# A change to a kernel

A Trainium2 kernel in raw Bass. Each change is traced through the code before it is run; then its result is given, and at the end why.

## The inputs

From the reference program:

~~~python
kernel_name = 'mk_seq_postln_d1_jaxref_r8_bf8b39'
~~~

The reference program's inputs, by name, type and shape:

~~~text
L0_attn_batch: float32 [16, 256, 128]
L0_attn_Wq: float32 [128, 128]
L0_attn_Wk: float32 [128, 128]
L0_attn_Wv: float32 [128, 128]
L0_attn_Wo: float32 [128, 128]
L0_attn_omega: float32 [128, 64]
L0_attn_W1: float32 [128, 512]
L0_attn_b1: float32 [512]
L0_attn_W2: float32 [512, 128]
L0_attn_b2: float32 [128]
L0_attn_gamma: float32 [128]
L0_attn_beta: float32 [128]
L0_ffn_router_w1: float32 [128, 128]
L0_ffn_router_w2: float32 [128, 16]
L0_ffn_w1: float32 [16, 128, 256]
L0_ffn_w2: float32 [16, 128, 256]
L0_ffn_w3: float32 [16, 256, 128]
~~~

## The kernel

This version passes the check below. Parts that the changes do not touch are left out, as marked.

~~~python
from contextlib import ExitStack
import concourse.bass as bass
from concourse import mybir
ALU = mybir.AluOpType
ACT = mybir.ActivationFunctionType
AX = mybir.AxisListType
F32 = mybir.dt.float32
F32R = mybir.dt.float32r
BF16 = mybir.dt.bfloat16
I32 = mybir.dt.int32
U32 = mybir.dt.uint32
ds = bass.ds
P = 128
INNER_EPS = 1e6
FEAT_EPS = 1e-6
LN_EPS = 1e-5
WEIGHT_EPS = 1e-9
def post_ln_block(nc, x, Wq, Wk, Wv, Wo, omega, W1, b1, W2, b2, gamma, beta,
                  router_w1, router_w2, w1, w2, w3, logits, out):
    B, S, D = x.shape
    M, DH = omega.shape
    H = D // DH
    FF = W1.shape[1]
    FC = FF // P
    E, _, EF = w1.shape
    EC = EF // P
    HID = router_w1.shape[1]
    T = S // P
    CAP = 2 * S // E
    G = B * E // P
    BG = B // G
    EQ = P // CAP
    CH = E // EQ
    SLOTS = E * CAP
    ES = B * CAP
    NF = 2 * H
    assert D == P and M == P and T == 2 and H == 2 and S == 256 and HID == P
    assert SLOTS == 512 and ES == 512 and B % 2 == 0 and E % EQ == 0 and G == 2
    SCALE = float(DH) ** -0.25
    FEAT_SCALE = float(M) ** -0.5
    with ExitStack() as ctx:
        early = ctx.enter_context(ExitStack())
        def sb(name, shape, dt=F32, stack=ctx):
            return stack.enter_context(nc.sbuf_tensor(name, shape, dt))
        def eb(name, shape, dt=F32):
            return sb(name, shape, dt, early)
        def sem(name):
            return ctx.enter_context(nc.semaphore(name))
        bank = [ctx.enter_context(nc.psum_tensor(f"bank{n}", [P, 2, 512], F32)) for n in range(4)]
        def ps(n):
            return bank[n // 2][:, n % 2, :]
# ... lines 52 to 88 left out
        mask = eb("mask", [P, T * H, P])
# ... lines 90 to 115 left out
        diag = eb("diag", [P, H * T, P])
# ... lines 117 to 122 left out
        zT_h = eb("zT_h", [P, S], F32R)
        zT_l = eb("zT_l", [P, S], F32R)
        reluT = eb("reluT", [P, FC, S])
        resid = [eb(f"resid{k}", [P, S]) for k in range(2)]
        y2 = [eb(f"y2{k}", [P, T, D]) for k in range(2)]
        x2s = [eb(f"x2s{k}", [P, T, D]) for k in range(2)]
        rw1 = eb("rw1", [P, HID])
        rw2 = eb("rw2", [P, E])
        x2T = eb("x2T", [P, S])
        enz = eb("enz", [P, S])
        enz1 = eb("enz1", [P, S])
        sigm = eb("sigm", [P, S])
        silu = eb("silu", [P, S])
        lgs = [eb(f"lgs{k}", [E, S]) for k in range(2)]
        early.close()
        wh = [sb(f"wh{k}", [P, 2, EF], F32R) for k in range(2)]
        wl = [sb(f"wl{k}", [P, 2, EF], F32R) for k in range(2)]
        tokens = [sb(f"tokens{k}", [P, SLOTS], BF16) for k in range(2)]
        hot = [sb(f"hot{k}", [P, T, SLOTS], F32R) for k in range(2)]
# ... lines 142 to 165 left out
        s_negmax = sem("s_negmax"); s_exp0 = sem("s_exp0"); s_exp = sem("s_exp")
        s_v = sem("s_v"); s_vs = sem("s_vs")
        s_ft0 = sem("s_ft0"); s_ft1 = sem("s_ft1"); s_feat = sem("s_feat")
        s_sc = sem("s_sc"); s_diag = sem("s_diag"); s_cross = sem("s_cross")
        s_av = sem("s_av"); s_den = sem("s_den"); s_rden = sem("s_rden"); s_y1 = sem("s_y1")
        s_y = sem("s_y"); s_st = sem("s_st"); s_mv = sem("s_mv")
        s_ve = sem("s_ve"); s_rstd = sem("s_rstd"); s_zhat = sem("s_zhat")
        s_zt = sem("s_zt"); s_zTh = sem("s_zTh"); s_zTl = sem("s_zTl")
        s_f1a = sem("s_f1a"); s_f1b = sem("s_f1b"); s_relu = sem("s_relu")
        s_f2 = sem("s_f2"); s_resid = sem("s_resid"); s_y2 = sem("s_y2")
        s_st2 = sem("s_st2"); s_mv2 = sem("s_mv2"); s_ve2 = sem("s_ve2"); s_rstd2 = sem("s_rstd2")
        s_x2 = sem("s_x2"); s_x2cp = sem("s_x2cp"); s_x2t = sem("s_x2t"); s_x2T = sem("s_x2T")
        s_hid = sem("s_hid"); s_enz = sem("s_enz"); s_enz1 = sem("s_enz1"); s_sigm = sem("s_sigm")
        s_silu = sem("s_silu"); s_lgp = sem("s_lgp"); s_lgs = sem("s_lgs")
        s_lst = [sem(f"s_lst{k}") for k in range(2)]
        s_lg = [sem(f"s_lg{g}") for g in range(G)]
        s_top = [sem(f"s_top{g}") for g in range(G)]
        s_texp = sem("s_texp"); s_lists = sem("s_lists"); s_tpe = sem("s_tpe"); s_maps = sem("s_maps")
        s_bc = sem("s_bc"); s_tokens = sem("s_tokens"); s_hot = sem("s_hot"); s_x2h = sem("s_x2h"); s_x2l = sem("s_x2l")
        s_g = sem("s_g"); s_xgh = sem("s_xgh"); s_xgl = sem("s_xgl")
        s_ew = [sem(f"s_ew{j}") for j in range(EQ)]
        s_wh = sem("s_wh"); s_wl = sem("s_wl")
# ... lines 188 to 193 left out
        def after(eng, s, n):
            if isinstance(n, int) and n < 0:
                return
            eng.wait_ge(s, n + 1)
        def live(n, count):
            return not isinstance(n, int) or 0 <= n < count
        def pipeline(eng, body, count, before, behind, turn=2, lo=4):
            hi = (count - before) // turn * turn
            for i in range(-before, lo):
                body(i, i // turn, i % turn)
            with eng.Fori(lo // turn, hi // turn) as h:
                for k in range(turn):
                    body(h * turn + k, h, k)
            for i in range(hi, count + behind):
                body(i, i // turn, i % turn)
        CHOICE = (B - 2) // 2 * 2 + 1
        block = ctx.enter_context(nc.Block())
        @block.sync
        def _(sp):
            x_t = x.rearrange("b (t p) d -> b p t d", p=P)
            def fixed(n):
                return n if isinstance(n, int) else sp.snap(n)
            for h in range(H):
                sp.dma_start(om_raw[:, h, :], omega).then_inc(s_ld_feat, 16)
            sp.dma_start(w_raw[:, 0, :], Wq).then_inc(s_ld_feat, 16)
            sp.dma_start(w_raw[:, 1, :], Wk).then_inc(s_ld_feat, 16)
            sp.dma_start(wf1[:], W1).then_inc(s_ld_f1, 16)
            with nc.allow_non_contiguous_dma(reason="bias and scale vectors as columns"):
                sp.dma_start(b1c[:], b1.rearrange("(c p) -> p c", p=P)).then_inc(s_ld_f1, 16)
                sp.dma_start(gam[:], gamma.rearrange("(p a) -> p a", a=1)).then_inc(s_ld_f1, 16)
                sp.dma_start(bet[:], beta.rearrange("(p a) -> p a", a=1)).then_inc(s_ld_f1, 16)
            for t in range(T):
                sp.dma_start(x_all[:, :, t * D:(t + 1) * D],
                             x[:, t * P:(t + 1) * P, :].rearrange("b p d -> p b d")).then_inc(s_x_all, 16)
            def load_expert(e, k):
                e = ds(fixed(e), 1)
                sp.dma_start(wgv[k][:, 0, :], w1[e].rearrange("e d f -> d (e f)")).then_inc(s_ew[k], 16)
                sp.dma_start(wgv[k][:, 1, :], w2[e].rearrange("e d f -> d (e f)")).then_inc(s_ew[k], 16)
                sp.dma_start(wdn[k][:], w3[e].rearrange("e (c p) d -> p (e c) d", p=P)).then_inc(s_ew[k], 16)
            def loads(i, k):
                done = fixed(i + (-1))
                sp.wait_ge(s_xt, done)
                sp.dma_start(xs[k][:], x[ds(i, 1)].rearrange("b (t p) d -> p (b t) d", p=P)).then_inc(s_xs[k], 16)
            def stores(b, k):
                done = fixed(b + 1)
                sp.wait_ge(s_lgs, done)
                sp.dma_start(logits[ds(b, 1)].rearrange("b e s -> (b e) s"), lgs[k][:]).then_inc(s_lst[k], 16)
            def rows(g):
                for k in range(2):
                    sp.wait_ge(s_lst[k], 16 * (g + 1) * (BG // 2))
                sp.dma_start(lg[:, g, :], logits[g * BG:(g + 1) * BG].rearrange("b e s -> (b e) s")).then_inc(s_lg[g], 16)
            LAG = 7
            for i in range(2, LAG + 1):
                loads(i, i % 2)
                if i == LAG:
                    stores(0, 0)
            with sp.Fori((LAG + 1) // 2, B // 2) as h:
                for k in range(2):
                    loads(sp.snap(h * 2 + k), k)
                    stores(sp.snap(h * 2 + (k - LAG)), 1 - k)
            for j in range(EQ):
                load_expert(j, j)
            for b in range(B - LAG, B):
                stores(b, b % 2)
                if b == B - LAG:
                    rows(0)
            rows(1)
            def regroup(c, j):
                k = j % 2
                chunk, done = ds(fixed(c + 0), 1), fixed(c * EQ + (j + 1))
                sp.wait_ge(s_ys, done)
                for r in range(EQ):
                    sp.dma_start(y_all[CAP * j:CAP * (j + 1), chunk, :, r, :].rearrange("p c q d -> p (c q) d"),
                                 ys[k][CAP * r:CAP * (r + 1), :, :]).then_inc(s_perm[k], 16)
            with sp.Fori(0, CH - 1) as c:
# ... lines 269 to 273 left out
            with sp.Fori(0, B // 2) as h:
                for k in range(2):
                    b, done = sp.snap(h * 2 + k), sp.snap(h * 2 + (k + 1))
                    sp.wait_ge(s_fin, done)
                    sp.dma_start(out[ds(b, 1)].rearrange("b (t p) d -> p (b t) d", p=P), outs[k][:]).then_inc(s_out[k], 16)
            for k in range(2):
                sp.wait_ge(s_out[k], 16 * (B // 2))
        @block.gpsimd
        def _(pool):
            pool.memset(ident[:], 0.0).then_inc(s_const, 1)
            pool.memset(mask[:], 1.0).then_inc(s_const, 1)
            pool.memset(minus_half[:], -0.5).then_inc(s_const, 1)
            pool.memset(inner_eps[:], INNER_EPS).then_inc(s_const, 1)
# ... lines 287 to 296 left out
            def inv_std(i, s_var, s_eps, s_done, q, eps):
                after(pool, s_var, i)
                pool.tensor_tensor(ve[q][:], mv[q][:, :, 1], eps[:], ALU.add).then_inc(s_eps, 1)
                after(pool, s_eps, i)
                pool.tensor_tensor(rstd[q][:], ve[q][:], minus_half[:], ALU.pow).then_inc(s_done, 1)
            def layer(i, h, k):
                if live(i, B):
                    if isinstance(i, int) and i == 0:
                        pool.wait_ge(s_ld_f2, 16 * (1 + T))
                        pool.wait_ge(s_x_all, 16 * T)
                    after(pool, s_y2, i - 2)
                    pool.tensor_tensor(resid[k][:].unsqueeze(1), x_all[:, ds(i, 1), :],
                                       b2r[:].rearrange("p t d -> p (t d)").unsqueeze(1), ALU.add).then_inc(s_resid, 1)
                if live(i - 2, B):
                    n = i - 2
                    after(pool, s_x2, n)
                    pool.tensor_copy(x2_all[:, ds(n, 1), :],
                                     x2s[k][:].rearrange("p t d -> p (t d)").unsqueeze(1)).then_inc(s_x2cp, 1)
                if live(i, B):
                    after(pool, s_zhat, i - 1)
                    inv_std(i, s_mv, s_ve, s_rstd, 2, inner_eps)
                if live(i - 1, B):
                    after(pool, s_x2, i - 3)
                    inv_std(i - 1, s_mv2, s_ve2, s_rstd2, 1 - k, ln_eps)
            pipeline(pool, layer, B, 2, 2)
            def gather(i, h, k):
                if live(i, B):
                    after(pool, s_x2h, i)
                    after(pool, s_g, i - 2)
                    pool.tensor_tensor(x2l[k][:].rearrange("p t d -> p (t d)").unsqueeze(1), x2_all[:, ds(i, 1), :],
                                       x2h[k][:].bitcast(F32).rearrange("p t d -> p (t d)").unsqueeze(1),
                                       ALU.subtract).then_inc(s_x2l, 1)
            pipeline(pool, gather, B, 0, 0)
            def expert(e, h, j):
                if live(e, E):
                    after(pool, s_wh, e)
                    after(pool, s_gv1, e - 2)
                    pool.tensor_tensor(wl[j % 2][:], wgv[j][:], wh[j % 2][:].bitcast(F32), ALU.subtract).then_inc(s_wl, 1)
            pipeline(pool, expert, E, 0, 0, EQ)
            def scatter(i, h, k):
                if live(i, B):
                    after(pool, s_fin, i - 2)
                    inv_std(i, s_mv3, s_ve3, s_rstd3, k, ln_eps)
            pipeline(pool, scatter, B, 0, 0)
        @block.scalar
        def _(act):
# ... lines 343 to 345 left out
            act.dma_start(wo[:], Wo).then_inc(s_ld_vo, 16)
            act.dma_start(xs[1][:], x_t[1]).then_inc(s_xs[1], 16)
            act.dma_start(wf2[:], W2.rearrange("(c p) d -> p c d", p=P)).then_inc(s_ld_f2, 16)
            for t in range(T):
                act.dma_start(b2r[:, t, :], b2.rearrange("(a d) -> a d", a=1).to_broadcast([P, D])).then_inc(s_ld_f2, 16)
            act.dma_start(rw1[:], router_w1).then_inc(s_ld_r, 16)
            act.dma_start(rw2[:], router_w2).then_inc(s_ld_r, 16)
            def high_part(j, k):
                act.activation(wh[k][:], wgv[j][:], ACT.Copy).then_inc(s_wh, 1)
            def exps(i, t):
                for f in range(NF):
                    n = t * NF + f
                    op = act.activation(feat[:, n, :], ps(t)[:, f * M:(f + 1) * M], ACT.Exp, bias=negmax[:, n:n + 1])
                op.then_inc((s_exp0, s_exp)[t], 1)
            def layer(i, h, k):
                if live(i, B):
                    after(act, s_ft0, i)
                    act.activation(featT[:, 0:H, :].rearrange("p f s -> p (f s)"), ps(2), ACT.Copy, bias=FEAT_EPS, scale=FEAT_SCALE)
                    after(act, s_ft1, i)
                    act.activation(featT[:, H:, :].rearrange("p f s -> p (f s)"), ps(3), ACT.Copy, bias=FEAT_EPS,
                                   scale=FEAT_SCALE).then_inc(s_feat, 1)
                if live(i - 3, B):
                    after(act, s_x2t, i - 3)
                    act.activation(x2T[:], ps(5)[:, 0:S], ACT.Copy).then_inc(s_x2T, 1)
                if live(i - 1, B):
                    after(act, s_zt, i - 1)
                    act.activation(zT_h[:], ps(7)[:, 0:S], ACT.Copy).then_inc(s_zTh, 1)
                if live(i + 1, B):
                    after(act, s_v, i + 1)
                    act.activation(vs[1 - k][:, :, :, 0:D], ps(6).rearrange("p (t h d) -> p t h d", t=T, h=H),
                                   ACT.Copy).then_inc(s_vs, 1)
                    after(act, s_negmax, i + 1)
                    exps(i + 1, 0)
                if live(i, B):
                    after(act, s_sc, i)
                    act.activation(cross[:].rearrange("p h s -> p (h s)"), ps(5)[:, 0:H * P], ACT.Copy).then_inc(s_cross, 1)
                if live(i + 1, B):
                    exps(i + 1, 1)
                if live(i - 1, B):
                    if isinstance(i, int) and i == 1:
                        act.wait_ge(s_f1_ev, 3)
                    for c in range(FC):
                        if c % 2 == 0:
                            after(act, (s_f1a, s_f1b)[c // 2], i - 1)
                        op = act.activation(reluT[:, c, :], ps(2 + c // 2)[:, c % 2 * S:(c % 2 + 1) * S], ACT.Relu,
                                            bias=b1s[:, c:c + 1])
                    op.then_inc(s_relu, 1)
                if live(i - 3, B):
                    after(act, s_hid, i - 3)
                    act.activation(enz[:], ps(6)[:, 0:S], ACT.Exp, scale=-1.0).then_inc(s_enz, 1)
                if live(i + 2, B):
                    after(act, s_xt, i + 2)
                    act.activation(xT_h[:], ps(0)[:, 0:S], ACT.Copy).then_inc(s_xTh, 1)
                if live(i - 3, B):
                    after(act, s_lgp, i - 3)
                    if not isinstance(i, int) or i >= 5:
                        act.wait_ge(s_lst[1 - k], h * 16 + (16 * k - 32))
                    act.activation(lgs[1 - k][:], ps(6)[0:E, 0:S], ACT.Copy).then_inc(s_lgs, 1)
                if isinstance(i, int) and i == CHOICE:
                    row_exps(0)
            def row_exps(g):
                act.wait_ge(s_top[g], 1)
                act.activation(lg[:, g, :], lg[:, g, :], ACT.Exp, bias=nmx[:, g:g + 1],
                               accum_out=ssum[:, g:g + 1]).then_inc(s_texp, 1)
            pipeline(act, layer, B, 2, 3, lo=6)
            row_exps(1)
            for e in range(2):
                act.wait_ge(s_ew[e], 48)
                high_part(e, e)
            def gather(i, h, k):
                if live(i, B):
                    after(act, s_g, i - 2)
                    act.activation(x2h[k][:].rearrange("p t d -> p (t d)").unsqueeze(1), x2_all[:, ds(i, 1), :],
                                   ACT.Copy).then_inc(s_x2h, 1)
                    after(act, s_bc, i)
                    after(act, s_hot, i - 2)
                    act.activation(tokens[k][:], ps(k), ACT.Copy).then_inc(s_tokens, 1)
                if live(i - 1, B):
                    after(act, s_g, i - 1)
                    act.activation(xgh[:, :, ds(i - 1, 1), :].rearrange("p e b c -> p (e b) c"),
                                   ps(3 - k).rearrange("p (e c) -> p e c", e=E), ACT.Copy).then_inc(s_xgh, 1)
            act.wait_ge(s_x2cp, B)
            pipeline(act, gather, B, 0, 1)
            def expert(e, h, j):
                k = j % 2
                if live(e, E) and not (isinstance(e, int) and e < 2):
                    act.wait_ge(s_ew[j], 48 * (h + 1) if isinstance(e, int) else h * 48 + 48)
                    after(act, s_gv1, e - 2)
                    high_part(j, k)
# ... lines 435 to 438 left out
                if live(e - 2, E):
                    after(act, s_yp, e - 2)
                    if not isinstance(e, int) or e >= 4:
                        act.wait_ge(s_perm[k], h * (32 * EQ) + (j // 2 - 1) * (16 * EQ))
                    act.activation(ys[k][:].rearrange("p q d -> p (q d)"), ps(4 + k), ACT.Copy).then_inc(s_ys, 1)
                if live(e - 1, E):
                    after(act, s_gv1, e - 1)
# ... lines 446 to 448 left out
            def scatter(i, h, k):
                if live(i, B):
                    after(act, s_c, i - 2)
                    for c in range(CH // 2):
                        op = act.activation(away[k][:, c, :], iota[:], ACT.Abs, bias=minus_tok[:, ds(i * CH + (CH // 2 + c), 1)])
                    op.then_inc(s_away, 1)
                    after(act, s_away, i)
                    for c in range(CH // 2):
                        col = ds(i * CH + (CH // 2 + c), 1)
                        op = act.activation(cold[k][:, CH // 2 + c, :], away[k][:, c, :], ACT.Relu, bias=slot_w[:, col],
                                            scale=minus_w[:, col])
                    op.then_inc(s_cold2, 1)
            pipeline(act, scatter, B, 0, 0)
        @block.vector
        def _(dve):
# ... lines 464 to 466 left out
            dve.tensor_reduce(m16[:], ident[:].rearrange("p (b e) -> p e b", e=E), AX.X, ALU.add).then_inc(s_sel, 1)
            dve.tensor_reduce(b8[:], ident[:].rearrange("p (b e) -> p b e", e=E), AX.X, ALU.add).then_inc(s_sel, 1)
            dve.tensor_copy(iota[:], iota_i[:]).then_inc(s_sel, 1)
            dve.tensor_copy(tok[:], tok_i[:]).then_inc(s_sel, 1)
# ... lines 471 to 477 left out
            def split(n, h, w_part):
                return w_part[:].rearrange("p (n h m) -> p n h m", n=n, h=H)[:, :, h, :]
            for h in range(H):
                dve.tensor_scalar(split(2, h, wfeat_h), ps(1 + h)[:, 0:2 * M].rearrange("p (n m) -> p n m", n=2), SCALE, None,
                                  ALU.mult).then_inc(s_prep_ev, 1)
            dve.wait_ge(s_prep_ev, 2 + H)
            for h in range(H):
                dve.scalar_tensor_tensor(split(2, h, wfeat_l), ps(1 + h)[:, 0:2 * M].rearrange("p (n m) -> p n m", n=2), SCALE,
                                         split(2, h, wfeat_h).bitcast(F32), ALU.mult, ALU.subtract).then_inc(s_prep_ev, 1)
            dve.wait_ge(s_vo_pe, 1)
            dve.tensor_copy(wT[:, 2], ps(3)[:, 0:D]).then_inc(s_vo_ev, 1)
# ... lines 489 to 492 left out
            for h in range(H):
                dve.tensor_tensor(wvo_l[:, h * D:(h + 1) * D], ps(4 + h)[:, 0:D], wvo_h[:, h * D:(h + 1) * D].bitcast(F32),
                                  ALU.subtract).then_inc(s_vo_ev, 1)
            def ffn_weights():
                dve.wait_ge(s_ld_f1, 16 * 4)
                dve.tensor_scalar(wf1_h[:], wf1[:], gam[:], None, ALU.mult).then_inc(s_f1_ev, 1)
                dve.wait_ge(s_f1_ev, 1)
                dve.scalar_tensor_tensor(wf1_l[:], wf1[:], gam[:], wf1_h[:].bitcast(F32), ALU.mult, ALU.subtract)\
                   .then_inc(s_f1_ev, 1)
                dve.wait_ge(s_f1_pe, 1)
                dve.tensor_tensor(b1s[:], ps(7)[:, 0:FC], b1c[:], ALU.add).then_inc(s_f1_ev, 1)
            def sums(src, q, s_stats):
                for t in range(T):
                    op = dve.bn_stats(stats[q][:, t, :], src[:, t, :])
                op.then_inc(s_stats, 1)
            def moments(sums_at, q, s_done):
                for t in range(T):
                    op = dve.bn_aggr(mv[q][:, t, :], stats[sums_at][:, t, :])
                op.then_inc(s_done, 1)
            def normalise(dst, src, q, s_done):
                for t in range(T):
                    op = dve.tensor_scalar(dst[:, t, :], src[:, t, :], mv[q][:, t, 0:1], rstd[q][:, t:t + 1],
                                           ALU.subtract, ALU.mult)
                op.then_inc(s_done, 1)
            def layer(i, h, k):
                if live(i + 1, B):
                    after(dve, s_proj0, i + 1)
                    dve.tensor_reduce(negmax[:, 0:NF], ps(0).rearrange("p (f m) -> p f m", f=NF), AX.X, ALU.max,
                                      negate=True)
                    after(dve, s_proj1, i + 1)
                    dve.tensor_reduce(negmax[:, NF:], ps(1).rearrange("p (f m) -> p f m", f=NF), AX.X, ALU.max,
                                      negate=True).then_inc(s_negmax, 1)
                if live(i - 1, B):
                    after(dve, s_zTh, i - 1)
                    dve.tensor_tensor(zT_l[:], ps(7)[:, 0:S], zT_h[:].bitcast(F32), ALU.subtract).then_inc(s_zTl, 1)
                if live(i, B):
                    after(dve, s_sc, i)
                    dve.tensor_tensor(diag[:].rearrange("p n s -> p (n s)"), ps(4), mask[:].rearrange("p n s -> p (n s)"),
                                      ALU.mult).then_inc(s_diag, 1)
                if isinstance(i, int) and i >= CHOICE and i - CHOICE < len(choice):
                    choice[i - CHOICE](0)
                if live(i - 2, B):
                    after(dve, s_rstd2, i - 2)
                    after(dve, s_x2t, i - 4)
                    after(dve, s_x2cp, i - 4)
                    normalise(x2s[k], y2[k], k, s_x2)
                if live(i - 3, B):
                    after(dve, s_enz, i - 3)
                    dve.tensor_scalar(enz1[:], enz[:], 1.0, None, ALU.add).then_inc(s_enz1, 1)
                    after(dve, s_enz1, i - 3)
                    dve.reciprocal(sigm[:], enz1[:]).then_inc(s_sigm, 1)
                    after(dve, s_sigm, i - 3)
                    dve.tensor_tensor(silu[:], ps(6)[:, 0:S], sigm[:], ALU.mult).then_inc(s_silu, 1)
                if live(i, B):
                    after(dve, s_av, i)
                    av = bank[2][:, :, 0:H * (D + 1)].rearrange("p t (h d) -> p t h d", h=H)
                    dve.tensor_scalar(den[:].unsqueeze(3), av[:, :, :, D:D + 1], FEAT_EPS, None, ALU.add).then_inc(s_den, 1)
                    after(dve, s_den, i)
                    dve.reciprocal(rden[:], den[:]).then_inc(s_rden, 1)
                    after(dve, s_rden, i)
                    if isinstance(i, int) and i == 0:
                        dve.wait_ge(s_x_all, 16 * T)
# ... lines 555 to 559 left out
                    for t in range(T):
                        op = dve.scalar_tensor_tensor(y[:, t, :], av[:, t, 1, 0:D], rden[:, t, 1:2], y1[:, t, :],
                                                      ALU.mult, ALU.add)
                    op.then_inc(s_y, 1)
                    after(dve, s_y, i)
                    sums(y, 1, s_st)
                if live(i + 2, B):
                    after(dve, s_xTh, i + 2)
                    if live(i, B):
                        after(dve, s_st, i)
                    dve.tensor_tensor(xT_l[:], ps(0)[:, 0:S], xT_h[:].bitcast(F32), ALU.subtract).then_inc(s_xTl, 1)
                elif live(i, B):
                    dve.wait_ge(s_st, i + 1)
                if live(i, B):
                    moments(1, 2, s_mv)
                if live(i - 1, B):
                    after(dve, s_f2, i - 1)
                    after(dve, s_resid, i - 1)
                    dve.tensor_tensor(y2[1 - k][:].rearrange("p t d -> p (t d)"), ps(7)[:, 0:S], resid[1 - k][:],
                                      ALU.add).then_inc(s_y2, 1)
                    after(dve, s_y2, i - 1)
                    sums(y2[1 - k], 0, s_st2)
# ... lines 582 to 593 left out
            def step(g, ins):
                done[g] += 1
                ins.then_inc(s_top[g], 1)
                dve.wait_ge(s_top[g], done[g])
            def row_maximum(g):
                dve.wait_ge(s_lg[g], 16)
                step(g, dve.tensor_reduce(nmx[:, g:g + 1], lg[:, g, :], AX.X, ALU.max, negate=True))
            def row_softmax(g):
                dve.wait_ge(s_texp, g + 1)
                step(g, dve.reciprocal(rsum[:, g:g + 1], ssum[:, g:g + 1]))
                step(g, dve.tensor_scalar(lg[:, g, :], lg[:, g, :], rsum[:, g:g + 1], None, ALU.mult))
            def top_tokens(g):
                for r in range(CAP // 8):
                    top = val[:, g, 8 * r:8 * r + 8]
                    step(g, dve.max(top, lg[:, g, :]))
                    step(g, dve.max_index(idx[:, g, 8 * r:8 * r + 8], top, lg[:, g, :]))
                    if r < CAP // 8 - 1:
                        step(g, dve.match_replace(lg[:, g, :], top, lg[:, g, :], -1.0))
            def gather_list(g):
                step(g, dve.tensor_copy(idxf[:, g], idx[:, g]))
                dve.tensor_tensor(r3[:, g], idxf[:, g].unsqueeze(1).to_broadcast([P, E, CAP]),
                                  m16[:].unsqueeze(2).to_broadcast([P, E, CAP]), ALU.mult).then_inc(s_lists, 1)
            def slot_lists(g):
                step(g, dve.tensor_reduce(wsum[:, g:g + 1], val[:, g], AX.X, ALU.add))
                step(g, dve.tensor_scalar(wsum[:, g:g + 1], wsum[:, g:g + 1], WEIGHT_EPS, None, ALU.add))
                step(g, dve.reciprocal(wrec[:, g:g + 1], wsum[:, g:g + 1]))
                step(g, dve.tensor_scalar(wgt[:, g], val[:, g], wrec[:, g:g + 1], None, ALU.mult))
                dve.tensor_tensor(idx4[:, g], idxf[:, g].unsqueeze(1).to_broadcast([P, EQ, CAP]),
                                  m4[:].unsqueeze(2).to_broadcast([P, EQ, CAP]), ALU.mult)
                dve.tensor_tensor(wgt4[:, g], wgt[:, g].unsqueeze(1).to_broadcast([P, EQ, CAP]),
                                  m4[:].unsqueeze(2).to_broadcast([P, EQ, CAP]), ALU.mult).then_inc(s_tpe, 1)
            choice = [row_maximum, row_softmax, top_tokens, gather_list, slot_lists]
            pipeline(dve, layer, B, 2, 3)
            for part in choice[4:]:
                part(0)
            for part in choice:
                part(1)
            def gather(i, h, k):
                if live(i, B):
                    after(dve, s_tokens, i)
                    after(dve, s_g, i - 2)
                    for t in range(T):
                        op = dve.tensor_scalar(hot[k][:, t, :], tokens[k][:], tok[:, t:t + 1], None, ALU.is_equal)
                    op.then_inc(s_hot, 1)
                if live(i - 1, B):
                    after(dve, s_xgh, i - 1)
                    row = ds(i - 1, 1)
                    dve.tensor_tensor(xgl[:, :, row, :].rearrange("p e b c -> p (e b) c"),
                                      ps(3 - k).rearrange("p (e c) -> p e c", e=E),
                                      xgh[:, :, row, :].rearrange("p e b c -> p (e b) c").bitcast(F32),
                                      ALU.subtract).then_inc(s_xgl, 1)
            pipeline(dve, gather, B, 0, 1)
            dve.wait_ge(s_tpe, G + 1)
            half = B * CH
            dve.tensor_copy(slot_tok[:], ps(6)[:, 0:half]).then_inc(s_maps, 1)
            dve.tensor_copy(slot_w[:], ps(7)[:, 0:half]).then_inc(s_maps, 1)
            dve.tensor_scalar(minus_tok[:], ps(6)[:, 0:half], -1.0, None, ALU.mult).then_inc(s_maps, 1)
            dve.tensor_scalar(minus_w[:], ps(7)[:, 0:half], -1.0, None, ALU.mult).then_inc(s_maps, 1)
            def expert(e, h, j):
                k = j % 2
                if live(e, E):
                    after(dve, s_yp, e - 2)
                    after(dve, s_sg0, e)
                    dve.tensor_tensor(hm[k][:, 0, :], sg[:, 0, :], ps(1), ALU.mult).then_inc(s_h0, 1)
                    after(dve, s_sg1, e)
                    dve.tensor_tensor(hm[k][:, 1, :], sg[:, 1, :], ps(3), ALU.mult).then_inc(s_h1, 1)
            pipeline(dve, expert, E, 0, 0, EQ)
            def cold_maps(i, k):
                after(dve, s_c, i - 2)
                for c in range(CH // 2):
                    col = ds(i * CH + c, 1)
                    op = dve.tensor_scalar(cold[k][:, c, :], iota[:], slot_tok[:, col], slot_w[:, col],
                                           ALU.is_equal, ALU.mult)
                op.then_inc(s_cold, 1)
            def scatter(i, h, k):
                if live(i + 1, B):
                    cold_maps(i + 1, 1 - k)
                if live(i, B):
                    after(dve, s_c, i)
                    after(dve, s_fin, i - 2)
                    dve.tensor_tensor(y3[k][:].rearrange("p t d -> p (t d)").unsqueeze(1), ps(k)[:, 0:S].unsqueeze(1),
                                      x2_all[:, ds(i, 1), :], ALU.add).then_inc(s_y3, 1)
                    after(dve, s_y3, i)
                    sums(y3[k], k, s_st3)
                    after(dve, s_st3, i)
                if live(i - 1, B):
                    after(dve, s_rstd3, i - 1)
                    if not isinstance(i, int) or i >= 3:
                        dve.wait_ge(s_out[1 - k], (h * 16 if k else h * 16 - 16))
                    normalise(outs[1 - k], y3[1 - k], 1 - k, s_fin)
                if live(i, B):
# ... lines 685 to 687 left out
        def _(pe):
# ... lines 689 to 706 left out
            def transposes(dst, src, s):
                for t in range(T):
                    op = pe.transpose(dst[:, t * P:(t + 1) * P], src[:, t, :], ident[:])
                op.then_inc(s, 1)
            def features(i):
                after(pe, s_exp, i)
                for f in range(NF):
                    for t in range(T):
                        op = pe.transpose(ps(2 + f // 2)[:, f % 2 * S + t * P:f % 2 * S + (t + 1) * P],
                                          feat[:, t * NF + f, :], ident[:])
                    if f % 2:
                        op.then_inc((s_ft0, s_ft1)[f // 2], 1)
            def project(i):
                if not live(i - 1, B) and i == 0:
                    pe.wait_ge(s_prep_ev, 2 + 2 * H)
                    pe.wait_ge(s_vo_ev, 1 + 2 * H)
                after(pe, s_xTl, i)
                after(pe, s_exp, i - 1)
                after(pe, s_lgs, i - 5)
                for t in range(T):
                    tile = slice(t * P, (t + 1) * P)
                    for n, (part, wf, wvo) in enumerate(((xT_l, wfeat_h, wvo_h), (xT_h, wfeat_h, wvo_h), (xT_h, wfeat_l, wvo_l))):
                        flags = dict(start=(n == 0), stop=(n == 2))
                        op = pe.matmul(ps(t), part[:, tile], wf[:], **flags)
                        if n == 2:
                            op.then_inc((s_proj0, s_proj1)[t], 1)
                        op = pe.matmul(ps(6)[:, t * H * D:(t + 1) * H * D], part[:, tile], wvo[:], **flags)
                op.then_inc(s_v, 1)
            def qk(i):
                after(pe, s_feat, i)
                after(pe, s_x2T, i - 3)
                after(pe, s_y, i - 1)
                for h in range(H):
                    q, kf = featT[:, h, :], featT[:, H + h, :]
                    for t in range(T):
                        tile = slice(t * P, (t + 1) * P)
                        pe.matmul(ps(4)[:, (h * T + t) * P:(h * T + t + 1) * P], kf[:, tile], q[:, tile], start=True, stop=True)
                    op = pe.matmul(ps(5)[:, h * P:(h + 1) * P], kf[:, 0:P], q[:, P:S], start=True, stop=True)
                op.then_inc(s_sc, 1)
            def attend(i, k):
                after(pe, s_diag, i)
                after(pe, s_cross, i)
                after(pe, s_vs, i)
                w = D + 1
                for h in range(H):
                    pe.matmul(ps(4)[:, h * w:(h + 1) * w], diag[:, h * T, :], vs[k][:, 0, h, :], start=True, stop=True)
                for h in range(H):
                    to = ps(5)[:, h * w:(h + 1) * w]
                    pe.matmul(to, cross[:, h, :], vs[k][:, 0, h, :], start=True, stop=False)
                    op = pe.matmul(to, diag[:, h * T + 1, :], vs[k][:, 1, h, :], start=False, stop=True)
                op.then_inc(s_av, 1)
            def ffn_up(i):
                if isinstance(i, int) and i == 0:
                    pe.wait_ge(s_f1_ev, 3)
                after(pe, s_zTl, i)
                for c in range(FC):
                    to, cols = ps(2 + c // 2)[:, c % 2 * S:(c % 2 + 1) * S], slice(c * P, (c + 1) * P)
                    pe.matmul(to, wf1_h[:, cols], zT_l[:], start=True, stop=False)
                    pe.matmul(to, wf1_h[:, cols], zT_h[:], start=False, stop=False)
                    op = pe.matmul(to, wf1_l[:, cols], zT_h[:], start=False, stop=True)
                    if c % 2:
                        op.then_inc((s_f1a, s_f1b)[c // 2], 1)
            def ffn_down(i, t):
                for c in range(FC):
                    op = pe.matmul(ps(7)[:, t * D:(t + 1) * D], reluT[:, c, t * P:(t + 1) * P], wf2[:, c, :],
                                   start=(c == 0), stop=(c == FC - 1))
                if t == T - 1:
                    op.then_inc(s_f2, 1)
            def layer(i, h, k):
                if live(i, B):
                    features(i)
                if live(i - 3, B):
                    after(pe, s_x2, i - 3)
                    after(pe, s_y, i - 1) if live(i - 1, B) else None
                    transposes(ps(5), x2s[1 - k], s_x2t)
                if live(i + 1, B):
                    project(i + 1)
                if live(i - 1, B):
                    after(pe, s_zhat, i - 1)
                    after(pe, s_y2, i - 2)
                    transposes(ps(7), zhat, s_zt)
                if live(i, B):
                    qk(i)
                if live(i - 1, B):
                    ffn_up(i - 1)
                if live(i - 3, B):
                    if isinstance(i, int) and i == 3:
                        pe.wait_ge(s_ld_r, 16 * 2)
                    after(pe, s_x2T, i - 3)
                    if live(i + 1, B):
                        after(pe, s_vs, i + 1)
                    else:
                        after(pe, s_lgs, i - 4)
                    pe.matmul(ps(6)[:, 0:S], rw1[:], x2T[:], start=True, stop=True).then_inc(s_hid, 1)
                if live(i, B):
                    attend(i, k)
                if live(i - 1, B):
                    if isinstance(i, int) and i == 1:
                        pe.wait_ge(s_ld_f2, 16 * (1 + T))
                    after(pe, s_relu, i - 1)
                    ffn_down(i - 1, 0)
                    ffn_down(i - 1, 1)
                if live(i - 3, B):
                    after(pe, s_silu, i - 3)
                    pe.matmul(ps(6)[0:E, 0:S], rw2[:], silu[:], start=True, stop=True).then_inc(s_lgp, 1)
                if live(i + 2, B):
                    if isinstance(i, int):
                        pe.wait_ge(s_xs[k], 16 * (h + 2))
                    else:
                        pe.wait_ge(s_xs[k], h * 16 + 32)
                    if live(i + 1, B):
                        after(pe, s_exp0, i + 1)
                    transposes(ps(0), xs[k], s_xt)
                if isinstance(i, int) and i == -1:
                    pe.wait_ge(s_ld_f1, 16 * 4)
                    for c in range(FC):
                        op = pe.matmul(ps(7)[:, c:c + 1], wf1[:, c * P:(c + 1) * P], bet[:], start=True, stop=True)
                    op.then_inc(s_f1_pe, 1)
            pipeline(pe, layer, B, 2, 3)
            pe.wait_ge(s_lists, G)
            def gather(i, h, k):
                if live(i + 1, B):
                    n = i + 1
                    after(pe, s_tokens, i - 1)
                    g = n // BG
                    pe.matmul(ps(1 - k), lb[:, ds(n, 1), :].rearrange("p a m -> p (a m)"),
                              r3[:, ds(g, 1)].rearrange("p a e c -> p (a e c)"), start=True, stop=True).then_inc(s_bc, 1)
                if live(i, B):
                    after(pe, s_hot, i)
                    after(pe, s_x2l, i)
                    after(pe, s_xgl, i - 2)
                    for t in range(T):
                        for part in (x2l, x2h):
                            op = pe.matmul(ps(2 + k), part[k][:, t, :], hot[k][:, t, :],
                                           start=(t == 0 and part is x2l), stop=(t == T - 1 and part is x2h))
                    op.then_inc(s_g, 1)
# ... lines 843 to 851 left out
                def gate_value(c, s):
                    xh, xl = (x[:, ds(e, 1)].rearrange("p a b c -> p (a b c)") for x in (xgh, xgl))
                    for n in range(2):
                        wide = slice(c * P, (c + 1) * P)
                        to = ps(2 * c + n)
                        pe.matmul(to, wl[k][:, n, wide], xh, start=True, stop=False)
                        pe.matmul(to, wh[k][:, n, wide], xl, start=False, stop=False)
                        op = pe.matmul(to, wh[k][:, n, wide], xh, start=False, stop=True)
                    op.then_inc(s, 1)
# ... lines 861 to 876 left out
            def scatter(i, h, k):
                if live(i, B):
                    after(pe, s_cold, i)
                    after(pe, s_cold2, i)
                    after(pe, s_y3, i - 2)
                    for t in range(T):
                        for c in range(CH):
                            src = y_flat[:, c, ds(i, 1), :].rearrange("p a d -> p (a d)")
                            op = pe.matmul(ps(k)[:, t * D:(t + 1) * D], cold[k][:, c, t * P:(t + 1) * P], src,
                                           start=(c == 0), stop=(c == CH - 1))
                    op.then_inc(s_c, 1)
# ... lines 888 to 891 left out
_INS = ['L0_attn_batch', 'L0_attn_Wq', 'L0_attn_Wk', 'L0_attn_Wv', 'L0_attn_Wo', 'L0_attn_omega', 'L0_attn_W1',
        'L0_attn_b1', 'L0_attn_W2', 'L0_attn_b2', 'L0_attn_gamma', 'L0_attn_beta', 'L0_ffn_router_w1',
        'L0_ffn_router_w2', 'L0_ffn_w1', 'L0_ffn_w2', 'L0_ffn_w3']
def kernel(**inputs):
# ... lines 896 to 901 left out
    for name in _INS:
        a = _np.ascontiguousarray(inputs[name])
        arrays[f"in_{name}_dram"] = a
        args.append(nc.dram_tensor(f"in_{name}_dram", a.shape, _mybir.dt.from_np(a.dtype), kind="ExternalInput").ap())
    shape = inputs['L0_attn_batch'].shape
    experts = inputs['L0_ffn_w1'].shape[0]
    logits = nc.dram_tensor("router_logits", (shape[0], experts, shape[1]), _mybir.dt.float32, kind="Internal").ap()
    res = nc.dram_tensor("out_0_dram", shape, _mybir.dt.float32, kind="ExternalOutput").ap()
# ... lines 910 to 913 left out
~~~

## The check

Each version is built for the chip and then run in the instruction-level simulator with its race detector on. The run must end, and the outputs must be finite and agree with the reference within bounds. A version can fail by a data race, a semaphore race, a deadlock, NaN or inf, wrong values, a read of memory that it has not written, or a refusal by the build. The simulator fills memory that was never written with NaN and refuses most reads of bytes that still belong to an earlier tile.

## Change 1, to the kernel above

~~~diff
--- before.py
+++ after.py
@@ -15,6 +15,7 @@
 FEAT_EPS = 1e-6
 LN_EPS = 1e-5
 WEIGHT_EPS = 1e-9
+EXP_MAX = 1e38
 def post_ln_block(nc, x, Wq, Wk, Wv, Wo, omega, W1, b1, W2, b2, gamma, beta,
                   router_w1, router_w2, w1, w2, w3, logits, out):
     B, S, D = x.shape
@@ -129,6 +130,7 @@
         rw1 = eb("rw1", [P, HID])
         rw2 = eb("rw2", [P, E])
         x2T = eb("x2T", [P, S])
+        z = eb("z", [P, S])
         enz = eb("enz", [P, S])
         enz1 = eb("enz1", [P, S])
         sigm = eb("sigm", [P, S])
@@ -175,7 +177,7 @@
         s_f2 = sem("s_f2"); s_resid = sem("s_resid"); s_y2 = sem("s_y2")
         s_st2 = sem("s_st2"); s_mv2 = sem("s_mv2"); s_ve2 = sem("s_ve2"); s_rstd2 = sem("s_rstd2")
         s_x2 = sem("s_x2"); s_x2cp = sem("s_x2cp"); s_x2t = sem("s_x2t"); s_x2T = sem("s_x2T")
-        s_hid = sem("s_hid"); s_enz = sem("s_enz"); s_enz1 = sem("s_enz1"); s_sigm = sem("s_sigm")
+        s_hid = sem("s_hid"); s_z = sem("s_z"); s_enz = sem("s_enz"); s_enz1 = sem("s_enz1"); s_sigm = sem("s_sigm")
         s_silu = sem("s_silu"); s_lgp = sem("s_lgp"); s_lgs = sem("s_lgs")
         s_lst = [sem(f"s_lst{k}") for k in range(2)]
         s_lg = [sem(f"s_lg{g}") for g in range(G)]
@@ -242,21 +244,18 @@
                 for k in range(2):
                     sp.wait_ge(s_lst[k], 16 * (g + 1) * (BG // 2))
                 sp.dma_start(lg[:, g, :], logits[g * BG:(g + 1) * BG].rearrange("b e s -> (b e) s")).then_inc(s_lg[g], 16)
-            LAG = 7
-            for i in range(2, LAG + 1):
+            LAG = 8
+            for i in range(2, LAG):
                 loads(i, i % 2)
-                if i == LAG:
-                    stores(0, 0)
-            with sp.Fori((LAG + 1) // 2, B // 2) as h:
+            with sp.Fori(LAG // 2, B // 2) as h:
                 for k in range(2):
                     loads(sp.snap(h * 2 + k), k)
-                    stores(sp.snap(h * 2 + (k - LAG)), 1 - k)
+                    stores(sp.snap(h * 2 + (k - LAG)), k)
             for j in range(EQ):
                 load_expert(j, j)
+            rows(0)
             for b in range(B - LAG, B):
                 stores(b, b % 2)
-                if b == B - LAG:
-                    rows(0)
             rows(1)
             def regroup(c, j):
                 k = j % 2
@@ -352,7 +351,7 @@
             act.dma_start(rw2[:], router_w2).then_inc(s_ld_r, 16)
             def high_part(j, k):
                 act.activation(wh[k][:], wgv[j][:], ACT.Copy).then_inc(s_wh, 1)
-            def exps(i, t):
+            def exps(t):
                 for f in range(NF):
                     n = t * NF + f
                     op = act.activation(feat[:, n, :], ps(t)[:, f * M:(f + 1) * M], ACT.Exp, bias=negmax[:, n:n + 1])
@@ -374,13 +373,14 @@
                     after(act, s_v, i + 1)
                     act.activation(vs[1 - k][:, :, :, 0:D], ps(6).rearrange("p (t h d) -> p t h d", t=T, h=H),
                                    ACT.Copy).then_inc(s_vs, 1)
-                    after(act, s_negmax, i + 1)
-                    exps(i + 1, 0)
                 if live(i, B):
                     after(act, s_sc, i)
                     act.activation(cross[:].rearrange("p h s -> p (h s)"), ps(5)[:, 0:H * P], ACT.Copy).then_inc(s_cross, 1)
-                if live(i + 1, B):
-                    exps(i + 1, 1)
+                if live(i - 3, B):
+                    after(act, s_hid, i - 3)
+                    after(act, s_silu, i - 4)
+                    act.activation(z[:], ps(6)[:, 0:S], ACT.Copy).then_inc(s_z, 1)
+                    act.activation(enz[:], ps(6)[:, 0:S], ACT.Exp, scale=-1.0).then_inc(s_enz, 1)
                 if live(i - 1, B):
                     if isinstance(i, int) and i == 1:
                         act.wait_ge(s_f1_ev, 3)
@@ -390,24 +390,25 @@
                         op = act.activation(reluT[:, c, :], ps(2 + c // 2)[:, c % 2 * S:(c % 2 + 1) * S], ACT.Relu,
                                             bias=b1s[:, c:c + 1])
                     op.then_inc(s_relu, 1)
-                if live(i - 3, B):
-                    after(act, s_hid, i - 3)
-                    act.activation(enz[:], ps(6)[:, 0:S], ACT.Exp, scale=-1.0).then_inc(s_enz, 1)
+                if live(i + 1, B):
+                    after(act, s_negmax, i + 1)
+                    for t in range(T):
+                        exps(t)
                 if live(i + 2, B):
                     after(act, s_xt, i + 2)
                     act.activation(xT_h[:], ps(0)[:, 0:S], ACT.Copy).then_inc(s_xTh, 1)
-                if live(i - 3, B):
-                    after(act, s_lgp, i - 3)
-                    if not isinstance(i, int) or i >= 5:
-                        act.wait_ge(s_lst[1 - k], h * 16 + (16 * k - 32))
-                    act.activation(lgs[1 - k][:], ps(6)[0:E, 0:S], ACT.Copy).then_inc(s_lgs, 1)
+                if live(i - 4, B):
+                    after(act, s_lgp, i - 4)
+                    if not isinstance(i, int) or i >= 6:
+                        act.wait_ge(s_lst[k], h * 16 - 32)
+                    act.activation(lgs[k][:], ps(6)[0:E, 0:S], ACT.Copy).then_inc(s_lgs, 1)
                 if isinstance(i, int) and i == CHOICE:
                     row_exps(0)
             def row_exps(g):
                 act.wait_ge(s_top[g], 1)
                 act.activation(lg[:, g, :], lg[:, g, :], ACT.Exp, bias=nmx[:, g:g + 1],
                                accum_out=ssum[:, g:g + 1]).then_inc(s_texp, 1)
-            pipeline(act, layer, B, 2, 3, lo=6)
+            pipeline(act, layer, B, 2, 4, lo=6)
             row_exps(1)
             for e in range(2):
                 act.wait_ge(s_ew[e], 48)
@@ -515,6 +516,21 @@
                                            ALU.subtract, ALU.mult)
                 op.then_inc(s_done, 1)
             def layer(i, h, k):
+                if live(i - 4, B):
+                    after(dve, s_enz, i - 4)
+                    dve.tensor_scalar(enz1[:], enz[:], EXP_MAX, 1.0, ALU.min, ALU.add).then_inc(s_enz1, 1)
+                    after(dve, s_enz1, i - 4)
+                    dve.reciprocal(sigm[:], enz1[:]).then_inc(s_sigm, 1)
+                    after(dve, s_sigm, i - 4)
+                    after(dve, s_lgp, i - 5)
+                    dve.tensor_tensor(silu[:], z[:], sigm[:], ALU.mult).then_inc(s_silu, 1)
+                if live(i - 1, B):
+                    after(dve, s_zTh, i - 1)
+                    dve.tensor_tensor(zT_l[:], ps(7)[:, 0:S], zT_h[:].bitcast(F32), ALU.subtract).then_inc(s_zTl, 1)
+                if live(i, B):
+                    after(dve, s_sc, i)
+                    dve.tensor_tensor(diag[:].rearrange("p n s -> p (n s)"), ps(4), mask[:].rearrange("p n s -> p (n s)"),
+                                      ALU.mult).then_inc(s_diag, 1)
                 if live(i + 1, B):
                     after(dve, s_proj0, i + 1)
                     dve.tensor_reduce(negmax[:, 0:NF], ps(0).rearrange("p (f m) -> p f m", f=NF), AX.X, ALU.max,
@@ -522,13 +538,6 @@
                     after(dve, s_proj1, i + 1)
                     dve.tensor_reduce(negmax[:, NF:], ps(1).rearrange("p (f m) -> p f m", f=NF), AX.X, ALU.max,
                                       negate=True).then_inc(s_negmax, 1)
-                if live(i - 1, B):
-                    after(dve, s_zTh, i - 1)
-                    dve.tensor_tensor(zT_l[:], ps(7)[:, 0:S], zT_h[:].bitcast(F32), ALU.subtract).then_inc(s_zTl, 1)
-                if live(i, B):
-                    after(dve, s_sc, i)
-                    dve.tensor_tensor(diag[:].rearrange("p n s -> p (n s)"), ps(4), mask[:].rearrange("p n s -> p (n s)"),
-                                      ALU.mult).then_inc(s_diag, 1)
                 if isinstance(i, int) and i >= CHOICE and i - CHOICE < len(choice):
                     choice[i - CHOICE](0)
                 if live(i - 2, B):
@@ -536,13 +545,6 @@
                     after(dve, s_x2t, i - 4)
                     after(dve, s_x2cp, i - 4)
                     normalise(x2s[k], y2[k], k, s_x2)
-                if live(i - 3, B):
-                    after(dve, s_enz, i - 3)
-                    dve.tensor_scalar(enz1[:], enz[:], 1.0, None, ALU.add).then_inc(s_enz1, 1)
-                    after(dve, s_enz1, i - 3)
-                    dve.reciprocal(sigm[:], enz1[:]).then_inc(s_sigm, 1)
-                    after(dve, s_sigm, i - 3)
-                    dve.tensor_tensor(silu[:], ps(6)[:, 0:S], sigm[:], ALU.mult).then_inc(s_silu, 1)
                 if live(i, B):
                     after(dve, s_av, i)
                     av = bank[2][:, :, 0:H * (D + 1)].rearrange("p t (h d) -> p t h d", h=H)
@@ -623,9 +625,7 @@
                 dve.tensor_tensor(wgt4[:, g], wgt[:, g].unsqueeze(1).to_broadcast([P, EQ, CAP]),
                                   m4[:].unsqueeze(2).to_broadcast([P, EQ, CAP]), ALU.mult).then_inc(s_tpe, 1)
             choice = [row_maximum, row_softmax, top_tokens, gather_list, slot_lists]
-            pipeline(dve, layer, B, 2, 3)
-            for part in choice[4:]:
-                part(0)
+            pipeline(dve, layer, B, 2, 4)
             for part in choice:
                 part(1)
             def gather(i, h, k):
@@ -722,7 +722,8 @@
                     pe.wait_ge(s_vo_ev, 1 + 2 * H)
                 after(pe, s_xTl, i)
                 after(pe, s_exp, i - 1)
-                after(pe, s_lgs, i - 5)
+                after(pe, s_enz, i - 5)
+                after(pe, s_lgs, i - 6)
                 for t in range(T):
                     tile = slice(t * P, (t + 1) * P)
                     for n, (part, wf, wvo) in enumerate(((xT_l, wfeat_h, wvo_h), (xT_h, wfeat_h, wvo_h), (xT_h, wfeat_l, wvo_l))):
@@ -777,7 +778,8 @@
                     features(i)
                 if live(i - 3, B):
                     after(pe, s_x2, i - 3)
-                    after(pe, s_y, i - 1) if live(i - 1, B) else None
+                    if live(i - 1, B):
+                        after(pe, s_y, i - 1)
                     transposes(ps(5), x2s[1 - k], s_x2t)
                 if live(i + 1, B):
                     project(i + 1)
@@ -787,8 +789,6 @@
                     transposes(ps(7), zhat, s_zt)
                 if live(i, B):
                     qk(i)
-                if live(i - 1, B):
-                    ffn_up(i - 1)
                 if live(i - 3, B):
                     if isinstance(i, int) and i == 3:
                         pe.wait_ge(s_ld_r, 16 * 2)
@@ -796,19 +796,25 @@
                     if live(i + 1, B):
                         after(pe, s_vs, i + 1)
                     else:
-                        after(pe, s_lgs, i - 4)
+                        after(pe, s_lgs, i - 5)
                     pe.matmul(ps(6)[:, 0:S], rw1[:], x2T[:], start=True, stop=True).then_inc(s_hid, 1)
+                if live(i - 1, B):
+                    ffn_up(i - 1)
                 if live(i, B):
                     attend(i, k)
+                if live(i - 4, B):
+                    after(pe, s_silu, i - 4)
+                    if live(i - 3, B):
+                        after(pe, s_enz, i - 3)
+                    else:
+                        after(pe, s_lgs, i - 5)
+                    pe.matmul(ps(6)[0:E, 0:S], rw2[:], silu[:], start=True, stop=True).then_inc(s_lgp, 1)
                 if live(i - 1, B):
                     if isinstance(i, int) and i == 1:
                         pe.wait_ge(s_ld_f2, 16 * (1 + T))
                     after(pe, s_relu, i - 1)
                     ffn_down(i - 1, 0)
                     ffn_down(i - 1, 1)
-                if live(i - 3, B):
-                    after(pe, s_silu, i - 3)
-                    pe.matmul(ps(6)[0:E, 0:S], rw2[:], silu[:], start=True, stop=True).then_inc(s_lgp, 1)
                 if live(i + 2, B):
                     if isinstance(i, int):
                         pe.wait_ge(s_xs[k], 16 * (h + 2))
@@ -822,7 +828,7 @@
                     for c in range(FC):
                         op = pe.matmul(ps(7)[:, c:c + 1], wf1[:, c * P:(c + 1) * P], bet[:], start=True, stop=True)
                     op.then_inc(s_f1_pe, 1)
-            pipeline(pe, layer, B, 2, 3)
+            pipeline(pe, layer, B, 2, 4, lo=6)
             pe.wait_ge(s_lists, G)
             def gather(i, h, k):
                 if live(i + 1, B):
~~~

### Trace

1. Hunks, in order.
- `EXP_MAX = 1e38`; new SBUF buffer `z` [P, S] F32 (1 KiB per partition) in `early`; new semaphore `s_z`.
- Sync: `LAG` 7 to 8, prologue loads 2..7, stores with slot `k`, `rows(0)` moved ahead of the tail stores.
- ACT: `exps(t)` moved after relu; `z` and `enz` (i-3) moved ahead of relu; `lgs` delayed to i-4 with slot `k` and a new `s_lst` count; `behind` 4.
- DVE: silu chain delayed to i-4, put at the top, reading `z` instead of `ps(6)`; negmax moved after diag; `behind` 4; the tail `choice[4:]` removed.
- PE: `project` waits `s_enz` i-5 and `s_lgs` i-6; hid before `ffn_up`; lgp delayed to i-4 and ahead of `ffn_down`; `behind` 4, `lo=6`.

2. Sizes. `SLOTS = E*CAP = 512`, `ES = B*CAP = 512`, so B = E. `G = B*E/P = 2` gives B = E = 16, CAP = 32, EQ = 4, BG = 8. `hi` = 14, `CHOICE` = 15. ACT and PE loop i over 6..13, DVE over 4..13. `live` is true for a dynamic i: i-4 runs from 2 on ACT and PE and from 0 on DVE, and i+2 ends at 15. All are truly live.
DVE at i=4 waits `s_lgp` >= 0, which holds at once. That is right, since there is no earlier lgp.

3. `ps(6)` on PE. Iteration i writes v(i+1), hid(i-3), lgp(i-4) in that order. Can any write overtake a reader?
- v(i+1) to hid(i-3): `after(pe, s_vs, i + 1)` follows the only reader of v.
- hid(i-3) to lgp(i-4): `after(pe, s_enz, i - 3)`. ACT reads `z` and then `enz` from the bank, and only the second increment is awaited. The Trainium skill says ScalarE is strict FIFO, and engine-attached updates fire on completion, so `s_enz` comes after the read for `z`.
- lgp(i-4) to v(i+2): `project(i+2)` waits `s_lgs` at i+2-6 = i-4.
DVE no longer reads `ps(6)` in the layer, so the DVE/ACT pairing on this bank goes away.

4. The drain of the same bank. At i=15, `live(16)` is false and hid(12) waits `s_lgs` 10; lgp(10) was issued at i=14. The last v(15) was issued at i=14, where hid(11) waited `s_vs` 15. At i=19 hid is dead, so lgp(15) waits `s_lgs` 14, the occupant from i=18. The bank is guarded to the end.

5. `z`, `enz`, `silu` ownership. ACT writes `z`(i-3) after `s_silu` i-4. DVE reads `z`(i-4) in the product that increments `s_silu`, and `enz`(i-4) is read two ops before it. Thus one wait covers both overwrites. DVE reads `z` after `s_enz` i-4, and the `z` write precedes that `enz` on the same queue. `silu` is rewritten after `s_lgp` i-5, the matmul that read it. First trip: ACT i=3 writes `z`(0), and DVE i=4 reads it; no unwritten bytes are read. Nobody waits on `s_z`, and it gates nothing.

6. New operands. `tensor_scalar(enz1, enz, EXP_MAX, 1.0, min, add)` has two immediates on SBUF fp32. Does the clamp harm values? For enz below 1e38 it is the old 1+enz; above, sigm is about 1e-38 and silu is about zero, as with the old 1/inf. Values are kept.

7. negmax, exps and the feature buffers. negmax(i+1) is overwritten after `s_proj0` i+1, and `project(i+1)` waited `s_exp` i, so exps(i) has read it. exps(i+1) overwrites `feat`; features(i) read it, and ACT waited `s_ft0`/`s_ft1` for i at the top. `ps(0)` is rewritten by the transposes of i+2 after `s_exp0` i+1. Each of the moves keeps its guard.

8. Does the new order block itself? In iteration i: PE project needs only results of i-1. ACT vs needs `s_v`; cross needs qk; `enz`(i-3) needs hid, which needs vs, earlier on ACT, and `s_silu` i-4, at the top of DVE i. That needs `s_enz` i-4 (ACT i-1) and lgp(i-5) (PE i-1). DVE zT_l needs zT_h on ACT; diag needs qk; ffn_up needs zT_l; relu needs ffn_up; attend needs diag and cross; lgp(i-4) needs silu(i-4) and `enz`(i-3), both already passed. ffn_down needs relu, which now precedes exps on ACT; exps needs negmax, after diag on DVE. The transposes of i+2 need exps. DVE xT_l needs xT_h, then y2 needs ffn_down. Every edge points backwards in this listing. Some DVE lines near the end of the layer are left out; the diff leaves them as they are.

9. Moving hid before `ffn_up`: `x2T` is awaited by `s_x2T` i-3 and next overwritten only after the following transposes, which PE issues after hid. ffn_up overwrites `ps(2)`, `ps(3)` after qk waited `s_feat` i; features(i+1) come after ffn_down waited `s_relu`. Intact.

10. Sync counts. Loop h=4..7 loads 8..15 and stores 0..7, slot `k` matching b's parity because 8 is even. ACT lgs(i-4) overwrites slot k last used for i-6 = 2(h-3)+k, the (h-2)th store of that slot: 16(h-2) = `h * 16 - 32`. At i=6 this is 16 (store 0), and at i=19, h=9, 112 (store 13, the seventh odd one). Two stores on one `s_lst[k]` never overlap, because lgs(b+2) waits for store b.

11. `rows(0)` waits 16*4 = 64 on each semaphore; stores 0..7 give four each, all issued in the loop. Can its new place stall sync for ever? lgs(7) is at ACT i=11 and needs store 5. lgs(8), lgs(9) need stores 6 and 7, issued already; lgs(10) at i=14 needs store 8, issued after `rows(0)`, which depends only on lgs(7) and earlier. loads(15) waits x13's transposes at PE i=11, and x15 is wanted at i=13. No cycle. `rows(1)` waits 128, which is all eight per slot.

12. `choice`: DVE now runs i=15..19, five trips for five parts, so the removed tail `choice[4:]` for group 0 is done at i=19. `row_maximum(0)` at i=15 needs `rows(0)`; `row_exps(0)` ends ACT i=15 after lgs(11), which needs store 9, issued after `rows(0)`; `row_softmax(0)` at i=16 waits it. Each part runs once per group.

13. After the layers. PE waits `s_lists` >= 2, hence group 1's rows, hence every store and every lgs. ACT's `row_exps(1)` waits `s_top[1]`, which has the same ancestry. Late buffers laid over `early`, including the shifted `enz`..`lgs`, are thus written after their users end. The full allocation is partly left out; the growth is 1 KiB.

14. Weighing. No fault emerged. The riskiest new access is lgp(i-4) overwriting `ps(6)` between hid and the next v; it is closed by `after(pe, s_enz, i - 3)` before it and `after(pe, s_lgs, i - 6)` behind it. The forecast is that the version passes.

Verdict before the run: it passes the check (chance of passing: 90 in 100).

### Result

The version passed the check.

## Why change 1 passed

A near version failed with a data race:

~~~text
PsumBankConflict: PSUM bank conflict (core 0): DVE READ(bank3) and the earlier PE WRITE(bank3) both use PSUM bank 6, partitions 0-31, and nothing orders them: the earlier instruction is PE instruction #1057 and engine DVE is only synchronized with PE instructions through #1054.
Prior Instruction I-3212 :  PE Matmult out=[dt.float32@bank3_set+32:[[1024, 128], [1, 32]]] in=[dt.float32@r32_set:[[32, 128], [1, 32]], dt.float32@idx4_set+128:[[256, 128], [1, 128]]] start_tensor_calc=True stop_tensor_calc=True tile_size=(128, 128) tile_position=(0, 0) 
[cut]
~~~

From that version to this one:

~~~diff
--- before.py
+++ after.py
@@ -627,6 +627,4 @@
             choice = [row_maximum, row_softmax, top_tokens, gather_list, slot_lists]
             pipeline(dve, layer, B, 2, 4)
-            for part in choice[4:]:
-                part(0)
             for part in choice:
                 part(1)
~~~

The easiest place to break is the count on `s_tpe`. `pipeline(dve, layer, B, 2, 4)` with B = 16 runs i to 19. CHOICE is 15, so i - CHOICE reaches 4 and `choice[4]`, `slot_lists`, already runs for group 0 inside the pipeline. With `behind` 3, i stopped at 18, and the tail `choice[4:]` supplied that part. Removing the tail keeps one `slot_lists` per group.

Each call ends in `.then_inc(s_tpe, 1)`. DVE reads `ps(6)` and `ps(7)` after `dve.wait_ge(s_tpe, G + 1)`, which is 3: two DVE increments and, by inference, one from left-out PE lines. The rule, from the code: the wait proves the PE write only while DVE alone contributes two.

The near version kept the tail, so `slot_lists(0)` ran twice and DVE's own increments reached 3. The message shows this: a DVE read of bank3 in PSUM bank 6, which is `ps(6)`, is unordered with PE #1057, and DVE is synchronised only through #1054. That matmul reads `idx4_set+128`, group 1's half, and writes at `bank3_set+32`. The reader is likely `dve.tensor_copy(slot_tok[:], ps(6)[:, 0:half])`. The Trainium skill says the hardware does not arbitrate such a collision.

The trace in hindsight. The forecast was right. Step 12 decided it: `choice` has five parts, i runs 15 to 19, and "Each part runs once per group". That is the fact the near version breaks, though the step never followed it to `s_tpe` or the wait for 3. Step 14 named another place as riskiest, the `ps(6)` hand-over inside the layer; the run reported nothing there. Step 13 rested on the left-out allocation for the buffer overlay, and step 8 on left-out DVE lines near the end of the layer; the pass settles both for the simulator. No second fault was named.

To carry over. When a pipeline's drain length changes, recount which staged parts now run inside it, and check that every wait on a semaphore shared by two engines that is meant to prove the other engine's work still cannot reach its value from the waiting engine's own increments alone.
